# A change to a kernel

A Trainium2 kernel in raw Bass. Each change is traced through the code before it is run; then its result is given, and at the end why.

## The inputs

The reference program's inputs, by name, type and shape:

~~~text
x: float32 [8, 512, 256]
cond_256: float32 [8, 64]
L0_cond_q_right: float32 [4, 64]
L0_cond_spectral_gate: float32 [1, 1, 1, 64]
L0_ffn_W_in: float32 [256, 256]
L0_ffn_b_in: float32 [256]
L0_ffn_W_gate: float32 [256, 8]
L0_ffn_b_gate: float32 [8]
L0_ffn_W1: float32 [8, 256, 1024]
L0_ffn_b1: float32 [8, 1024]
L0_ffn_W2: float32 [8, 1024, 256]
L0_ffn_b2: float32 [8, 256]
L0_ffn_W_out: float32 [256, 256]
L0_ffn_b_out: float32 [256]
~~~

## The kernel

This version passes the check below.

~~~python
import concourse.bass as bass
from concourse import mybir
from contextlib import ExitStack
RMAX = bass.bass_isa.ReduceOp.max
def moe_program(nc, x, cond, q_right, gate, W_in, b_in, W_gate, b_gate, W1, b1, W2, b2, W_out, b_out, out):
    f32, f16, i32 = mybir.dt.float32, mybir.dt.float16, mybir.dt.int32
    ALU, ACT, AX = mybir.AluOpType, mybir.ActivationFunctionType, mybir.AxisListType
    P = 128
    N, D = x.shape
    E, _, F = W1.shape
    KD, KF = D // P, F // P
    NT = N // P
    K = 2
    TS = 256
    H = TS // P
    NTILE = (K * N + E * (TS - 1)) // TS
    NA = NTILE * H
    CH = D // 4
    NCOND = cond.shape[0]
    XG = 4
    OB = 8
    zbuf = nc.dram_tensor("z_by_token", (N, D), f32, kind="Internal").ap()
    ybuf = nc.dram_tensor("y_by_choice", (K * N + NTILE * TS, D), f32, kind="Internal").ap()
    ctx = ExitStack()
    with ctx:
        def sb(name, shape, dt):
            return ctx.enter_context(nc.sbuf_tensor(name, shape, dt))
        def sem(name):
            return ctx.enter_context(nc.semaphore(name))
        bank = [ctx.enter_context(nc.psum_tensor(f"bank{i}", [P, 512], f32)) for i in range(8)]
        FB = [bank[i] for i in (0, 1, 6, 7)]
        XB = [bank[i] for i in (2, 3)]
        YB = [bank[i] for i in (4, 5)]
        w1s = sb("w1s", [P, E, 2, KD, F], f16)
        w2s = sb("w2s", [P, E, 2, KF, D], f16)
        ident = sb("ident", [P, P], f32)
        ones = sb("ones", [P, P], f32)
        ones16 = sb("ones16", [P, P], f16)
        before = sb("before", [P, P], f16)
        mask = sb("mask", [P, CH], f32)
        iota_row = sb("iota_row", [P, P], f32)
        iota_e = sb("iota_e", [P, E], f32)
        choice_id = sb("choice_id", [P, K, NT], f32)
        pad_row = sb("pad_row", [P, NA], f32)
        scan_keep = sb("scan_keep", [P, E, NT], f32)
        qsrc = sb("qsrc", [P, 4 + NCOND + 1], f32)
        winr = sb("winr", [P, KD, D], f32)
        wgr = sb("wgr", [P, KD, E], f32)
        brow = sb("brow", [E * KF + KD, P], f32)
        bgr = sb("bgr", [1, E], f32)
        b2b = sb("b2b", [P, E, D], f32)
        boutb = sb("boutb", [P, D], f32)
        wout = sb("wout", [P, KD, D], f32)
        lq = sb("lq", [P, 4, 4], f32)
        rq = sb("rq", [P, 4, 4], f32)
        coef = sb("coef", [P, 4, 4], f32)
        ctmp = sb("ctmp", [P, 4, 4], f32)
        nrm = sb("nrm", [P, 8, 2], f32)
        qsq = sb("qsq", [P, 16], f32)
        binb = sb("binb", [P, D], f32)
        wg = sb("wg", [P, KD, E], f32)
        bT = sb("bT", [P, E * KF + KD], f32)
        bg = sb("bg", [P, E], f32)
        last1 = w1s[:, E - 1].bitcast(f32).rearrange("p l k f -> p (l k f)")
        last2 = w2s[:, E - 1].bitcast(f32).rearrange("p l k f -> p (l k f)")
        lg, pr, t3 = (last2[:, i * NT * E:(i + 1) * NT * E].rearrange("p (t e) -> p t e", t=NT) for i in range(3))
        oh = last2[:, 3 * NT * E:5 * NT * E].rearrange("p (k t e) -> p k t e", k=K, t=NT)
        tot, incl, sv = (last2[:, i * NT * E:(i + 1) * NT * E].rearrange("p (e t) -> p e t", e=E) for i in (5, 6, 7))
        ohb = w1s[:, E - 1].bitcast(f32).rearrange("p l k f -> p (l k f)").rearrange("p (s i c) -> p s i c", s=2, i=OB)
        oha = sb("oha", [P, 2, OB, NA], f32)
        rt = last1[:, 0:KD * D].rearrange("p (k d) -> p k d", k=KD)
        binrep = last1[:, 512:512 + KD * P].rearrange("p (k d) -> p k d", k=KD)
        xt_sb = last1[:, 1024:2048].rearrange("p (s t k c) -> p s t k c", s=2, t=2, k=KD)
        weff, wefft = (last2[:, i * KD * D:(i + 1) * KD * D].rearrange("p (k d) -> p k d", k=KD) for i in range(2))
        m16 = sb("m16", [P, E, NT], f16)
        mx = sb("mx", [P, 8, NT], f32)
        route = sb("route", [P, K, NT], f32)
        cnt = sb("cnt", [P, 6, E], f32)
        cnti = sb("cnti", [P, 2, E], i32)
        slot = sb("slot", [P, K, NT], f32)
        sloti = sb("sloti", [P, 3, K, NT], i32)
        slotab = sb("slotab", [P, 2, K, NT], f32)
        ptmp = sb("ptmp", [P, NA], f32)
        dst = sb("dst", [P, NA], i32)
        src = sb("src", [P, 2, NA], i32)
        tile_e = sb("tile_e", [1, NTILE], i32)
        te = sb("te", [1, 2, NTILE, E], f32)
        xss = sb("xss", [P, NT // 2], f32)
        xmax = sb("xmax", [P, 2], f32)
        wss = sb("wss", [P, E, 2], f32)
        bss = sb("bss", [P, E], f32)
        sq = sb("sq", [P, E, 2], f32)
        hw = sb("hw", [P, E, 2], i32)
        hk = sb("hk", [P, E, 2], i32)
        s12 = sb("s12", [P, E, 2], i32)
        sqo = sb("sqo", [P, 1 + E], f32)
        ho = sb("ho", [P, 1 + E], i32)
        sx = sb("sx", [P, 2], i32)
        hf = sb("hf", [P, 3, 1 + 2 * E], f32)
        kk = sb("kk", [P, 6, E], f32)
        cbits = sb("cbits", [P, 3, 2, E], i32)
        b1p = sb("b1p", [P, E, KF], f32)
        b1sq = sb("b1sq", [P, E, KF], f32)
        junk = sb("junk", [P, 2048], f16)
        zst = w1s[:, E - 2].bitcast(f32).rearrange("p l k f -> p (l k f)").rearrange("p (s c) -> p s c", s=4)
        zj = w2s[:, E - 2, 0].rearrange("p k d -> p (k d)")[:, 0:2 * D]
        RAW = KD * F
        region = sb("region", [P, 4 * RAW + 2 * XG * D], f32)
        raw1 = region[:, 0:2 * RAW].rearrange("p (s k f) -> p s k f", s=2, k=KD)
        raw2 = region[:, 2 * RAW:4 * RAW].rearrange("p (s k f) -> p s k f", s=2, k=KF)
        xin = region[:, 4 * RAW:4 * RAW + 2 * XG * D].rearrange("p (s t d) -> p s t d", s=2, t=XG)
        gx = region[:, 4 * RAW:4 * RAW + 2 * H * D].rearrange("p (s h d) -> p s h d", s=2, h=H)
        ysb = region[:, 4 * RAW + 2 * H * D:4 * RAW + 4 * H * D].rearrange("p (s h d) -> p s h d", s=2, h=H)
        midf = region[:, 0:KF * TS].rearrange("p (b c) -> p b c", b=4)
        xs = region[:, KF * TS:(KF + 2 * KD) * TS].bitcast(f16).rearrange("p (s l k t) -> p s l k t", s=2, l=2, k=KD)
        mids = region[:, (KF + 2 * KD) * TS:(3 * KF + 2 * KD) * TS].bitcast(f16).rearrange(
            "p (s l b c) -> p s l b c", s=2, l=2, b=4)
        CT = 2
        NS = NT // CT
        SL = 4
        fin = w1s[:].bitcast(f32).rearrange("p e l k f -> p (e l k f)")
        def fin_cut(at, n, pattern, **sizes):
            return fin[:, at * D:(at + n) * D].rearrange(pattern, **sizes)
        yin = fin_cut(0, SL * CT * K, "p (s t k d) -> p s t k d", s=SL, t=CT, k=K)
        xfin = fin_cut(16, SL * CT, "p (s t d) -> p s t d", s=SL, t=CT)
        xb = fin_cut(24, SL * CT, "p (s t d) -> p s t d", s=SL, t=CT)
        osb = fin_cut(32, SL * CT, "p (s t d) -> p s t d", s=SL, t=CT)
        ztok = fin_cut(40, 2 * CT, "p (s t d) -> p s t d", s=2, t=CT)
        y1r = fin_cut(44, 2 * CT, "p (s t d) -> p s t d", s=2, t=CT)
        zt = fin_cut(48, 2 * CT, "p (s t k c) -> p s t k c", s=2, t=CT, k=KD)
        s_q, s_win, s_small, s_late = sem("q_loaded"), sem("win_loaded"), sem("small_loaded"), sem("late_loaded")
        s_x = [sem(f"x_loaded{i}") for i in range(2)]
        s_w1 = [sem(f"w1_loaded{i}") for i in range(2)]
        s_w2 = [sem(f"w2_loaded{i}") for i in range(2)]
        s_const = sem("constants_ready")
        s_pc = sem("pool_chain")
        s_lr = sem("quaternion_tables_ready")
        s_dc = sem("dve_chain")
        s_ac = sem("act_chain")
        s_rep = sem("bias_replicas_ready")
        s_n2 = sem("norm_squares_ready")
        s_root = sem("norm_roots_ready")
        s_rt = sem("rotation_ready")
        s_btp = sem("biases_transposed")
        s_bt = sem("biases_copied")
        s_wep = sem("wefft_product")
        s_we = sem("wefft_copied")
        s_wgp = sem("gate_product")
        s_wg = sem("gate_copied")
        s_xtp = sem("x_transposed")
        s_xt = sem("xt_copied")
        s_zpr, s_zc, s_zsq = sem("z_and_logits_product"), sem("z_copied"), sem("z_squared")
        s_zst = [sem(f"z_stored{i}") for i in range(4)]
        s_ml = sem("logits_less_max")
        s_exp = sem("exp_ready")
        s_m = sem("choices_ready")
        s_rank = sem("ranks_product")
        s_ohe = sem("onehots_compared")
        s_oh = sem("onehots_ready")
        s_ohu = sem("onehots_used")
        s_ohp = sem("onehots_multiplied")
        s_idx = sem("slot_map_ready")
        s_xm = sem("z_norm_ready")
        s_xa = sem("z_norm_max_ready")
        s_sq1, s_sq2 = sem("w1_squared"), sem("w2_squared")
        s_sp, s_s = sem("norms_product"), sem("powers_ready")
        s_wh, s_wl = sem("weights_high"), sem("weights_low")
        s_bsq, s_bsp = sem("b1_squared"), sem("b1_norm_product")
        s_tab = sem("tables_ready")
        s_g = [sem(f"rows_gathered{i}") for i in range(2)]
        s_tp = sem("rows_transposed")
        s_xh, s_xl = sem("rows_high"), sem("rows_low")
        s_mp = sem("mid_product")
        s_mf = sem("mid_relu")
        s_mh, s_mq = sem("mid_high"), sem("mid_split")
        s_yp, s_ys = sem("y_product"), sem("y_ready")
        s_sc = [sem(f"rows_scattered{i}") for i in range(2)]
        s_yi = [sem(f"pairs_loaded{i}") for i in range(SL)]
        s_y1 = sem("first_choice_scaled")
        s_z = sem("choices_mixed")
        s_zp = sem("mix_transposed")
        s_zt = sem("mix_copied")
        s_op = sem("out_product")
        s_xb = sem("x_plus_bias")
        s_o = sem("out_ready")
        s_st = [sem(f"out_stored{i}") for i in range(SL)]
        block = ctx.enter_context(nc.Block())
        x_t = x.rearrange("(t p) d -> p t d", p=P)
        out_t = out.rearrange("(t p) d -> p t d", p=P)
        z_t = zbuf.rearrange("(t p) d -> p t d", p=P)
        y_t = ybuf[0:K * N, :].rearrange("(t p k) d -> p t k d", p=P, k=K)
        NG = NT // XG
        NB = NT * K // OB
        def quarter(e, i):
            if i < 2:
                return raw1[:, e % 2, i, :], w1s[:, e, 0, i, :], w1s[:, e, 1, i, :], s12[:, e, 0:1].bitcast(f32)
            k = slice((i - 2) * KF // 2, (i - 1) * KF // 2)
            return tuple(a.rearrange("p k d -> p (k d)") for a in (raw2[:, e % 2, k], w2s[:, e, 0, k], w2s[:, e, 1, k])
                         ) + (s12[:, e, 1:2].bitcast(f32),)
        def later(i, n):
            return not isinstance(i, int) or i >= n
        def tiles(eng, step):
            for a in range(4):
                step(a, a % 2, a // 2)
            with eng.Fori(2, NTILE // 2) as j:
                step(j * 2, 0, j)
                step(j * 2 + 1, 1, j)
            step(NTILE - 1, 0, NTILE // 2)
        def combine(eng, step):
            for i in range(SL):
                step(i, i, 0)
            with eng.Fori(1, NS // SL) as j:
                for q in range(SL):
                    step(j * SL + q, q, j)
        @block.sync
        def _(sp):
            for half in range(2):
                rows = slice(half * CH, (half + 1) * CH)
                with nc.allow_non_contiguous_dma(reason="a few hundred words, one per channel"):
                    sp.dma_start(qsrc[rows, 0:4], q_right.rearrange("c q -> q c")).then_inc(s_q, 16)
                    sp.dma_start(qsrc[rows, 4:4 + NCOND], cond.rearrange("c q -> q c")).then_inc(s_q, 16)
                    sp.dma_start(qsrc[rows, 4 + NCOND:5 + NCOND], gate.rearrange("c q -> q c")).then_inc(s_q, 16)
            sp.dma_start(winr[:], W_in.rearrange("(k p) n -> p k n", p=P)).then_inc(s_win, 16)
            sp.dma_start(binb[:], b_in.partition_broadcast(P)).then_inc(s_win, 16)
            sp.dma_start(wgr[:], W_gate.rearrange("(k p) n -> p k n", p=P)).then_inc(s_small, 16)
            sp.dma_start(brow[0:E * KF, :], b1.rearrange("e (c p) -> (e c) p", p=P)).then_inc(s_small, 16)
            sp.dma_start(brow[E * KF:E * KF + KD, :], b_in.rearrange("(k p) -> k p", p=P)).then_inc(s_small, 16)
            sp.dma_start(bgr[:], b_gate.rearrange("(a e) -> a e", a=1)).then_inc(s_small, 16)
            def load_x(g):
                if g >= 2:
                    sp.wait_ge(s_xtp, XG // 2 * (g - 1))
                sp.dma_start(xin[:, g % 2], x_t[:, g * XG:(g + 1) * XG, :]).then_inc(s_x[g % 2], 16)
            def load_w1(e):
                if e >= 2:
                    sp.wait_ge(s_wl, 4 * (e - 2) + 2)
                    sp.wait_ge(s_sq1, e - 1)
                sp.dma_start(raw1[:, e % 2], W1[e].rearrange("(k p) f -> p k f", p=P)).then_inc(s_w1[e % 2], 16)
            def load_w2(e):
                if e >= 2:
                    sp.wait_ge(s_sq2, e - 1)
                    sp.wait_ge(s_wl, 4 * (e - 1))
                sp.dma_start(raw2[:, e % 2], W2[e].rearrange("(k p) f -> p k f", p=P)).then_inc(s_w2[e % 2], 16)
            load_x(0)
            load_w1(0)
            load_w2(0)
            load_x(1)
            load_w1(1)
            load_w2(1)
            for g in range(2, NG):
                load_x(g)
                if g % 2 == 0:
                    load_w1(g // 2 + 1)
                    load_w2(g // 2 + 1)
            for e in range(NG // 2 + 1, E):
                load_w1(e)
                load_w2(e)
            sp.dma_start(wout[:], W_out.rearrange("(k p) n -> p k n", p=P)).then_inc(s_late, 16)
            sp.dma_start(b2b[:].rearrange("p e d -> p (e d)"),
                         b2.rearrange("e d -> (e d)").partition_broadcast(P)).then_inc(s_late, 16)
            sp.dma_start(boutb[:], b_out.partition_broadcast(P)).then_inc(s_late, 16)
            sp.wait_ge(s_sc[0], 16 * H * ((NTILE + 1) // 2))
            sp.wait_ge(s_sc[1], 16 * H * (NTILE // 2))
            def load(i, slot):
                if later(i, SL):
                    sp.wait_ge(s_z, i - (SL - 1))
                    sp.wait_ge(s_xb, i - (SL - 1))
                sp.dma_start(yin[:, slot], y_t[:, bass.ds(i * CT, CT)]).then_inc(s_yi[slot], 16)
                sp.dma_start(xfin[:, slot], x_t[:, bass.ds(i * CT, CT), :]).then_inc(s_yi[slot], 16)
            def store(i, slot):
                sp.wait_ge(s_o, i + 1)
                sp.dma_start(out_t[:, bass.ds(i * CT, CT), :], osb[:, slot]).then_inc(s_st[slot], 16)
            for i in range(SL):
                load(i, i)
            with sp.Fori(0, NS // SL - 1) as j:
                for q in range(SL):
                    load(j * SL + (q + SL), q)
                    store(j * SL + q, q)
            for i in range(NS - SL, NS):
                store(i, i % SL)
            for slot in range(SL):
                sp.wait_ge(s_st[slot], 16 * (NS // SL))
        @block.gpsimd
        def _(pool):
            chain = [0]
            def link(ins):
                chain[0] += 1
                ins.then_inc(s_pc, 1)
                pool.wait_ge(s_pc, chain[0])
            g = nc.gpsimd
            link(g.memset(ident[:], 0.0))
            g.affine_select(out=ident[:], in_=ident[:], compare_op=ALU.not_equal, fill=1.0, base=0,
                            pattern=[[-1, P]], channel_multiplier=1)
            link(g.memset(mask[:], 0.0))
            link(g.affine_select(out=mask[:], in_=mask[:], compare_op=ALU.not_equal, fill=1.0, base=0,
                                 pattern=[[-1, CH]], channel_multiplier=1))
            link(g.affine_select(out=mask[:], in_=mask[:], compare_op=ALU.not_equal, fill=1.0, base=-CH,
                                 pattern=[[-1, CH]], channel_multiplier=1))
            link(g.memset(before[:], 0.0))
            link(g.affine_select(out=before[:], in_=before[:], compare_op=ALU.is_ge, fill=1.0, base=0,
                                 pattern=[[-1, P]], channel_multiplier=1))
            g.memset(ones[:], 1.0)
            g.memset(ones16[:], 1.0)
            g.iota(iota_row[:], [[1, P]], base=0, channel_multiplier=0, allow_small_or_imprecise_dtypes=True)
            g.iota(iota_e[:], [[1, E]], base=-E, channel_multiplier=0, allow_small_or_imprecise_dtypes=True)
            g.iota(choice_id[:], [[1, K], [K * P, NT]], base=1, channel_multiplier=K,
                   allow_small_or_imprecise_dtypes=True)
            g.iota(pad_row[:], [[P, NA]], base=K * N + 1, channel_multiplier=1,
                   allow_small_or_imprecise_dtypes=True)
            link(g.memset(scan_keep[:], 1.0))
            g.memset(scan_keep[:, :, 0:1], 0.0).then_inc(s_const, 1)
            pool.wait_ge(s_q, 16 * 6)
            LQ = [[0, -1, -2, -3], [1, 0, -3, 2], [2, 3, 0, -1], [3, -2, 1, 0]]
            RQ = [[0, 1, 2, 3], [-1, 0, -3, 2], [-2, 3, 0, -1], [-3, -2, 1, 0]]
            for table, first, signs in ((lq, 4, LQ), (rq, 0, RQ)):
                for i in range(4):
                    for j in range(4):
                        q = signs[i][j]
                        last = g.tensor_scalar(table[:, i, j:j + 1], qsrc[:, first + abs(q):first + abs(q) + 1],
                                               -1.0 if q < 0 else 1.0, None, ALU.mult)
            last.then_inc(s_lr, 1)
            for i in range(NT // 2):
                pool.wait_ge(s_zc, i + 1)
                pool.dma_start(z_t[:, 2 * i:2 * i + 2, :], zst[:, i % 4].rearrange("p (t d) -> p t d", t=2)
                               ).then_inc(s_zst[i % 4], 16)
            pool.wait_ge(s_xm, 1)
            g.partition_all_reduce(xmax[:, 1:2], xmax[:, 0:1], P, RMAX).then_inc(s_xa, 1)
            for b in range(NB):
                pool.wait_ge(s_ohe, b + 1)
                k, t = divmod(b * OB, NT)
                g.tensor_tensor(oha[:, b % 2], oha[:, b % 2],
                                choice_id[:, k, t:t + OB].unsqueeze(2).to_broadcast([P, OB, NA]),
                                ALU.mult).then_inc(s_oh, 1)
            def gather(a):
                for h in range(H):
                    at = src[:, 1, a * H + h:a * H + h + 1]
                    g.indirect_dma_start(out=gx[:, a % 2, h, :], out_offset=None, in_=zbuf,
                                         in_offset=bass.IndirectOffsetOnAxis(ap=at, axis=0)).then_inc(s_g[a % 2], 16)
            def scatter(a):
                pool.wait_ge(s_ys, a + 1)
                for h in range(H):
                    at = dst[:, a * H + h:a * H + h + 1]
                    g.indirect_dma_start(out=ybuf, out_offset=bass.IndirectOffsetOnAxis(ap=at, axis=0),
                                         in_=ysb[:, a % 2, h, :], in_offset=None).then_inc(s_sc[a % 2], 16)
            pool.wait_ge(s_idx, 1)
            for q in range(4):
                pool.wait_ge(s_zst[q], 16 * (NT // 8))
            gather(0)
            gather(1)
            for a in range(NTILE):
                if a + 2 < NTILE:
                    pool.wait_ge(s_tp, a + 1)
                    gather(a + 2)
                if a:
                    scatter(a - 1)
            scatter(NTILE - 1)
            def add_bias(i, slot, j):
                pool.wait_ge(s_yi[slot], (j + 1) * 32)
                if later(i, SL):
                    pool.wait_ge(s_o, i - (SL - 1))
                g.tensor_tensor(xb[:, slot], xfin[:, slot], boutb[:].unsqueeze(1).to_broadcast([P, CT, D]),
                                ALU.add).then_inc(s_xb, 1)
            combine(pool, add_bias)
        @block.scalar
        def _(act):
            s = nc.scalar
            act.wait_ge(s_n2, 1)
            s.activation(nrm[:, 1, :], nrm[:, 0, :], ACT.Sqrt).then_inc(s_root, 1)
            def z_squares(i):
                act.wait_ge(s_zc, i + 1)
                if i:
                    act.wait_ge(s_zsq, i)
                s.activation(zj[:], zst[:, i % 4], ACT.Square, accum_out=xss[:, i:i + 1]).then_inc(s_zsq, 1)
            def w1_squares(e):
                act.wait_ge(s_w1[e % 2], 16 * (e // 2 + 1))
                if e:
                    act.wait_ge(s_sq2, e)
                s.activation(junk[:], raw1[:, e % 2].rearrange("p k f -> p (k f)"), ACT.Square,
                             accum_out=wss[:, e, 0:1]).then_inc(s_sq1, 1)
            def w2_squares(e):
                act.wait_ge(s_w2[e % 2], 16 * (e // 2 + 1))
                act.wait_ge(s_sq1, e + 1)
                s.activation(junk[:], raw2[:, e % 2].rearrange("p k f -> p (k f)"), ACT.Square,
                             accum_out=wss[:, e, 1:2]).then_inc(s_sq2, 1)
            def piece(e, i):
                if i == 0:
                    act.wait_ge(s_s, e + 1)
                    if e == E - 2:
                        for q in range(4):
                            act.wait_ge(s_zst[q], 16 * (NT // 8))
                raw, high, _, scale = quarter(e, i)
                s.activation(high, raw, ACT.Copy, scale=scale).then_inc(s_wh, 1)
                if i == 1 and e + 1 < E:
                    w1_squares(e + 1)
                if i == 2 and e + 1 < E:
                    w2_squares(e + 1)
            w1_squares(0)
            w2_squares(0)
            for i in range(4):
                piece(0, i)
            for g in range(NG):
                if g:
                    z_squares(2 * g - 1)
                z_squares(2 * g)
                for i in range(2):
                    piece(1 + g // 2, 2 * (g % 2) + i)
            z_squares(2 * NG - 1)
            piece(5, 0)
            act.wait_ge(s_ml, 1)
            s.activation(lg[:], t3[:], ACT.Exp).then_inc(s_exp, 1)
            for e in range(5, E):
                for i in range(1 if e == 5 else 0, 4):
                    if e == E - 1 and i == 0:
                        act.wait_ge(s_ohp, NB)
                    piece(e, i)
            act.wait_ge(s_tab, 1)
            def rows_high(a, par):
                act.wait_ge(s_tp, a + 1)
                s.activation(xs[:, par, 0].rearrange("p k t -> p (k t)"), XB[par][:], ACT.Copy,
                             scale=sx[:, 0:1].bitcast(f32)).then_inc(s_xh, 1)
            def tile(a, par, j):
                e = act.value_load(tile_e[0:1, bass.ds(a, 1)], min_val=0, max_val=E - 1)
                for b in range(4):
                    act.wait_ge(s_mp, a * 4 + (b + 1))
                    if later(a, 1):
                        act.wait_ge(s_mq, a * 4 + (b - 3))
                    for c in range(2):
                        m = s.activation(midf[:, b, c * TS:(c + 1) * TS], FB[b][:, c * TS:(c + 1) * TS], ACT.Relu,
                                         bias=b1p[:, bass.ds(e, 1), 2 * b + c:2 * b + c + 1].rearrange("p e c -> p (e c)"),
                                         scale=cbits[:, 0, 1, bass.ds(e, 1)].bitcast(f32))
                    m.then_inc(s_mf, 1)
                if not isinstance(a, int) or a < NTILE - 1:
                    rows_high(a + 1, 1 - par)
            rows_high(0, 0)
            tiles(act, tile)
            def copy_mix(i, par):
                act.wait_ge(s_zp, i + 1)
                if later(i, 2):
                    act.wait_ge(s_op, i - 1)
                s.activation(zt[:, par].rearrange("p t k c -> p (t k c)"), bank[par][:], ACT.Copy).then_inc(s_zt, 1)
            def scale_first(i, slot, j):
                act.wait_ge(s_yi[slot], (j + 1) * 32)
                if later(i, 2):
                    act.wait_ge(s_z, i - 1)
                for t in range(CT):
                    m = s.activation(y1r[:, slot % 2, t, :], yin[:, slot, t, 0, :], ACT.Copy,
                                     scale=route[:, 0, bass.ds(i * CT + t, 1)])
                m.then_inc(s_y1, 1)
                if later(i, 1):
                    copy_mix(i - 1, (slot + 1) % 2)
            combine(act, scale_first)
            copy_mix(NS - 1, (NS - 1) % 2)
        @block.vector
        def _(dve):
            v = nc.vector
            chain = [0]
            def link(ins):
                chain[0] += 1
                ins.then_inc(s_dc, 1)
                dve.wait_ge(s_dc, chain[0])
            def bc(ap, shape):
                return ap.to_broadcast(shape)
            dve.wait_ge(s_q, 16 * 6)
            link(v.tensor_tensor(qsq[:, 0:4 + NCOND], qsrc[:, 0:4 + NCOND], qsrc[:, 0:4 + NCOND], ALU.mult))
            v.tensor_reduce(nrm[:, 2, 0:1], qsq[:, 0:4], AX.X, ALU.add)
            link(v.tensor_reduce(nrm[:, 2, 1:2], qsq[:, 4:4 + NCOND], AX.X, ALU.add))
            v.tensor_scalar(nrm[:, 0, :], nrm[:, 2, :], 1e-8, None, ALU.add).then_inc(s_n2, 1)
            dve.wait_ge(s_lr, 1)
            for m in range(4):
                to = coef if m == 0 else ctmp
                link(v.tensor_tensor(to[:], bc(lq[:, :, m:m + 1], [P, 4, 4]), bc(rq[:, m:m + 1, :], [P, 4, 4]),
                                     ALU.mult))
                if m:
                    link(v.tensor_tensor(coef[:], coef[:], ctmp[:], ALU.add))
            dve.wait_ge(s_root, 1)
            link(v.reciprocal(nrm[:, 3, :], nrm[:, 1, :]))
            link(v.tensor_tensor(nrm[:, 4, :], nrm[:, 3, :], nrm[:, 0, :], ALU.mult))
            link(v.tensor_tensor(nrm[:, 5, :], nrm[:, 4, :], nrm[:, 1, :], ALU.add))
            link(v.tensor_scalar(nrm[:, 6, :], nrm[:, 5, :], 0.5, None, ALU.mult))
            link(v.reciprocal(nrm[:, 7, :], nrm[:, 6, :]))
            link(v.tensor_tensor(qsq[:, 12:13], nrm[:, 7, 0:1], nrm[:, 7, 1:2], ALU.mult))
            link(v.tensor_tensor(qsq[:, 13:14], qsq[:, 12:13], qsrc[:, 4 + NCOND:5 + NCOND], ALU.mult))
            link(v.tensor_scalar(coef[:], coef[:], qsq[:, 13:14], None, ALU.mult))
            dve.wait_ge(s_const, 1)
            for k in range(KD):
                for half in range(2):
                    rows = slice(half * CH, (half + 1) * CH)
                    for ci in range(4):
                        last = v.tensor_scalar(rt[rows, k, ci * CH:(ci + 1) * CH], mask[rows, :],
                                               coef[rows, 2 * k + half, ci:ci + 1], None, ALU.mult)
            last.then_inc(s_rt, 1)
            dve.wait_ge(s_btp, 1)
            v.tensor_copy(bT[:], bank[7][:, 0:E * KF + KD]).then_inc(s_bt, 1)
            dve.wait_ge(s_bt, 1)
            v.tensor_copy(binrep[:], bc(bT[:, E * KF:E * KF + KD].unsqueeze(2), [P, KD, P])).then_inc(s_rep, 1)
            def x_pair(i):
                dve.wait_ge(s_xtp, i + 1)
                if i >= 2:
                    dve.wait_ge(s_zpr, i - 1)
                v.tensor_copy(xt_sb[:, i % 2].rearrange("p t k c -> p (t k c)"), bank[4 + i % 2][:]).then_inc(s_xt, 1)
            def z_pair(i):
                dve.wait_ge(s_zpr, i + 1)
                if i >= 4:
                    dve.wait_ge(s_zst[i % 4], 16 * (i // 4))
                    dve.wait_ge(s_zsq, i - 3)
                v.tensor_tensor(zst[:, i % 4].rearrange("p (t d) -> p t d", t=2),
                                bank[i % 2][:].rearrange("p (t d) -> p t d", t=2),
                                bc(binb[:].unsqueeze(1), [P, 2, D]), ALU.add).then_inc(s_zc, 1)
            def powers(e):
                dve.wait_ge(s_sp, e + 1)
                link(v.tensor_copy(sq[:, e], bank[2][:, 2 * e:2 * e + 2]))
                link(v.tensor_scalar(hw[:, e], sq[:, e].bitcast(i32), 24, None, ALU.logical_shift_right))
                link(v.tensor_scalar(hk[:, e], hw[:, e], -1.0, 204.0, ALU.mult, ALU.add))
                v.tensor_scalar(s12[:, e], hk[:, e], 23, None, ALU.logical_shift_left).then_inc(s_s, 1)
                dve.wait_ge(s_s, e + 1)
            def piece(e, i):
                if i == 0:
                    powers(e)
                raw, high, low, scale = quarter(e, i)
                dve.wait_ge(s_wh, 4 * e + i + 1)
                v.scalar_tensor_tensor(low, raw, scale, high, ALU.mult, ALU.subtract).then_inc(s_wl, 1)
            x_pair(0)
            x_pair(1)
            for i in range(4):
                piece(0, i)
            dve.wait_ge(s_wep, 1)
            v.tensor_copy(weff.rearrange("p k d -> p (k d)"), bank[1][:])
            v.tensor_copy(wefft.rearrange("p k d -> p (k d)"), bank[6][:]).then_inc(s_we, 1)
            dve.wait_ge(s_wgp, 1)
            v.tensor_copy(wg[:].rearrange("p k e -> p (k e)"), bank[3][:, 0:KD * E])
            v.tensor_copy(bg[:], bank[3][:, 64:64 + E]).then_inc(s_wg, 1)
            for g in range(NG):
                if g:
                    x_pair(2 * g)
                    z_pair(2 * g - 1)
                    x_pair(2 * g + 1)
                z_pair(2 * g)
                for i in range(2):
                    piece(1 + g // 2, 2 * (g % 2) + i)
            z_pair(2 * NG - 1)
            T3 = [P, NT, E]
            def col(i):
                return mx[:, i, :]
            def wide(i):
                return bc(mx[:, i, :].unsqueeze(2), T3)
            def ie():
                return bc(iota_e[:].unsqueeze(1), T3)
            dve.wait_ge(s_zsq, NT // 2)
            v.tensor_reduce(xmax[:, 0:1], xss[:], AX.X, ALU.max).then_inc(s_xm, 1)
            dve.wait_ge(s_zpr, NT // 2)
            dve.wait_ge(s_wg, 1)
            link(v.tensor_tensor(lg[:], bank[6][:, 0:NT * E].rearrange("p (t e) -> p t e", t=NT),
                                 bc(bg[:].unsqueeze(1), T3), ALU.add))
            link(v.tensor_reduce(col(0), lg[:], AX.X, ALU.max))
            v.tensor_tensor(t3[:], lg[:], wide(0), ALU.subtract).then_inc(s_ml, 1)
            piece(5, 0)
            dve.wait_ge(s_exp, 1)
            link(v.tensor_reduce(col(1), lg[:], AX.X, ALU.add))
            link(v.reciprocal(col(2), col(1)))
            link(v.tensor_tensor(pr[:], lg[:], wide(2), ALU.mult))
            for k in range(K):
                link(v.tensor_reduce(col(3 + k), pr[:], AX.X, ALU.max))
                link(v.tensor_tensor(t3[:], pr[:], wide(3 + k), ALU.is_equal))
                link(v.tensor_tensor(t3[:], t3[:], ie(), ALU.mult))
                link(v.tensor_reduce(col(5), t3[:], AX.X, ALU.min))
                link(v.tensor_tensor(oh[:, k], ie(), wide(5), ALU.is_equal))
                if k == 0:
                    link(v.scalar_tensor_tensor(pr[:], oh[:, 0], -2.0, pr[:], ALU.mult, ALU.add))
            v.tensor_tensor(m16[:].rearrange("p e t -> p t e"), oh[:, 0], oh[:, 1], ALU.add).then_inc(s_m, 1)
            piece(5, 1)
            link(v.tensor_tensor(col(5), col(3), col(4), ALU.add))
            link(v.reciprocal(col(6), col(5)))
            link(v.tensor_tensor(route[:], mx[:, 3:5, :], bc(mx[:, 6:7, :], [P, K, NT]), ALU.mult))
            dve.wait_ge(s_rank, 1)
            rk = bank[4][:].rearrange("p (s e t) -> p s e t", s=2, e=E)
            link(v.tensor_copy(tot[:], rk[:, 1]))
            link(v.tensor_tensor_scan(incl[:].rearrange("p e t -> p (e t)"), scan_keep[:].rearrange("p e t -> p (e t)"),
                                      tot[:].rearrange("p e t -> p (e t)"), 0.0, ALU.mult, ALU.add))
            link(v.tensor_scalar(cnti[:, 0, :], incl[:, :, NT - 1], float(TS - 1), None, ALU.add))
            link(v.tensor_scalar(cnti[:, 1, :], cnti[:, 0, :], TS.bit_length() - 1, None, ALU.logical_shift_right))
            link(v.tensor_copy(cnt[:, 0, :], cnti[:, 1, :]))
            link(v.tensor_tensor_scan(cnt[:, 1, :], ones[:, 0:E], cnt[:, 0, :], 0.0, ALU.mult, ALU.add))
            link(v.tensor_tensor(cnt[:, 2, :], cnt[:, 1, :], cnt[:, 0, :], ALU.subtract))
            link(v.tensor_scalar(cnt[:, 3, :], cnt[:, 2, :], float(TS), None, ALU.mult))
            link(v.tensor_tensor(sv[:], incl[:], tot[:], ALU.subtract))
            link(v.tensor_tensor(sv[:], sv[:], rk[:, 0], ALU.add))
            link(v.tensor_tensor(sv[:], sv[:], bc(cnt[:, 3, :].unsqueeze(2), [P, E, NT]), ALU.add))
            for k in range(K):
                link(v.tensor_tensor(t3[:], oh[:, k], sv[:].rearrange("p e t -> p t e"), ALU.mult))
                link(v.tensor_reduce(slot[:, k, :], t3[:], AX.X, ALU.add))
            piece(5, 2)
            link(v.tensor_copy(sloti[:, 0], slot[:]))
            link(v.tensor_scalar(sloti[:, 1], sloti[:, 0], P.bit_length() - 1, None, ALU.logical_shift_right))
            link(v.tensor_scalar(sloti[:, 2], sloti[:, 0], P - 1, None, ALU.bitwise_and))
            link(v.tensor_copy(slotab[:], sloti[:, 1:3]))
            piece(5, 3)
            for b in range(NB):
                k, t = divmod(b * OB, NT)
                if b >= 2:
                    dve.wait_ge(s_ohp, b - 1)
                v.tensor_tensor(oha[:, b % 2], iota_row[:, 0:NA].unsqueeze(1).to_broadcast([P, OB, NA]),
                                slotab[:, 0, k, t:t + OB].unsqueeze(2).to_broadcast([P, OB, NA]),
                                ALU.is_equal).then_inc(s_ohe, 1)
                v.tensor_tensor(ohb[:, b % 2], iota_row[:].unsqueeze(1).to_broadcast([P, OB, P]),
                                slotab[:, 1, k, t:t + OB].unsqueeze(2).to_broadcast([P, OB, P]),
                                ALU.is_equal).then_inc(s_ohu, 1)
                if b % 2:
                    piece(6, b // 2)
            link(v.tensor_tensor(te[:, 0], bc(iota_row[0:1, 0:NTILE].unsqueeze(2), [1, NTILE, E]),
                                 bc(cnt[0:1, 1, :].unsqueeze(1), [1, NTILE, E]), ALU.is_ge))
            link(v.tensor_reduce(te[:, 1, :, 0], te[:, 0], AX.X, ALU.add))
            link(v.tensor_scalar(tile_e[:], te[:, 1, :, 0], float(E - 1), None, ALU.min))
            dve.wait_ge(s_ohp, NB)
            dmap = bank[7][:, 0:NA]
            link(v.scalar_tensor_tensor(ptmp[:], dmap, 0.0, pad_row[:], ALU.is_equal, ALU.mult))
            link(v.scalar_tensor_tensor(dst[:], dmap, -1.0, ptmp[:], ALU.add, ALU.add))
            link(v.tensor_scalar(src[:, 0, :], dmap, -1.0, 0.0, ALU.add, ALU.max))
            v.tensor_scalar(src[:, 1, :], src[:, 0, :], K.bit_length() - 1, None,
                            ALU.logical_shift_right).then_inc(s_idx, 1)
            for i in range(4):
                piece(7, i)
            link(v.tensor_tensor(b1sq[:].rearrange("p e c -> p (e c)"), bT[:, 0:E * KF], bT[:, 0:E * KF], ALU.mult))
            v.tensor_reduce(bss[:], b1sq[:], AX.X, ALU.add).then_inc(s_bsq, 1)
            dve.wait_ge(s_xa, 1)
            v.tensor_copy(sqo[:, 0:1], xmax[:, 1:2])
            dve.wait_ge(s_bsp, 1)
            link(v.tensor_copy(sqo[:, 1:1 + E], bank[2][:, 32:32 + E]))
            link(v.tensor_scalar(ho[:], sqo[:].bitcast(i32), 24, None, ALU.logical_shift_right))
            link(v.tensor_scalar(sx[:, 1:2], ho[:, 0:1], -1.0, 204.0, ALU.mult, ALU.add))
            link(v.tensor_scalar(sx[:, 0:1], sx[:, 1:2], 23, None, ALU.logical_shift_left))
            link(v.tensor_copy(hf[:, 0, 0:1 + E], ho[:]))
            link(v.tensor_copy(hf[:, 1, 0:2 * E], hw[:].rearrange("p e q -> p (e q)")))
            hx, hb = hf[:, 0, 0:1], hf[:, 0, 1:1 + E]
            h12 = hf[:, 1, 0:2 * E].rearrange("p (e q) -> p q e", q=2)
            link(v.tensor_scalar(kk[:, 0, :], h12[:, 0, :], hx, -62.0, ALU.add, ALU.add))
            link(v.tensor_tensor(kk[:, 1, :], kk[:, 0, :], hb, ALU.max))
            link(v.tensor_scalar(kk[:, 2, :], kk[:, 1, :], -1.0, 76.0, ALU.mult, ALU.add))
            link(v.tensor_tensor(kk[:, 3, :], kk[:, 2, :], h12[:, 0, :], ALU.add))
            link(v.tensor_scalar(kk[:, 3, :], kk[:, 3, :], hx, 127.0 - 154.0, ALU.add, ALU.add))
            link(v.tensor_tensor(kk[:, 4, :], h12[:, 1, :], kk[:, 2, :], ALU.subtract))
            link(v.tensor_scalar(kk[:, 4, :], kk[:, 4, :], 127.0 - 77.0, None, ALU.add))
            link(v.tensor_scalar(kk[:, 5, :], kk[:, 2, :], 127.0, None, ALU.add))
            link(v.tensor_scalar(cbits[:, :, 0, :], kk[:, 3:6, :], 1.0, 254.0, ALU.max, ALU.min))
            link(v.tensor_scalar(cbits[:, :, 1, :], cbits[:, :, 0, :], 23, None, ALU.logical_shift_left))
            dve.wait_ge(s_wl, 4 * E)
            dve.wait_ge(s_late, 16 * 3)
            v.tensor_tensor(b1p[:], bT[:, 0:E * KF].rearrange("p (e c) -> p e c", e=E), bc(cbits[:, 2, 1, :].bitcast(f32).unsqueeze(2), [P, E, KF]),
                            ALU.mult).then_inc(s_tab, 1)
            def rows_low(a, par):
                dve.wait_ge(s_xh, a + 1)
                v.scalar_tensor_tensor(xs[:, par, 1].rearrange("p k t -> p (k t)"), XB[par][:],
                                       sx[:, 0:1].bitcast(f32), xs[:, par, 0].rearrange("p k t -> p (k t)"),
                                       ALU.mult, ALU.subtract).then_inc(s_xl, 1)
            def y_out(a, par, before):
                e = dve.value_load(tile_e[0:1, bass.ds(a, 1)], min_val=0, max_val=E - 1)
                dve.wait_ge(s_yp, a + 1)
                if later(a, 2):
                    dve.wait_ge(s_sc[par], before * (16 * H))
                for h in range(H):
                    last = v.scalar_tensor_tensor(ysb[:, par, h, :], YB[par][:, h * D:(h + 1) * D],
                                                  cbits[:, 1, 1, bass.ds(e, 1)].bitcast(f32),
                                                  b2b[:, bass.ds(e, 1), :].rearrange("p e d -> p (e d)"),
                                                  ALU.mult, ALU.add)
                last.then_inc(s_ys, 1)
            def tile(a, par, j):
                for b in range(4):
                    dve.wait_ge(s_mf, a * 4 + (b + 1))
                    v.tensor_copy(mids[:, par, 0, b, :], midf[:, b, :]).then_inc(s_mh, 1)
                    dve.wait_ge(s_mh, a * 4 + (b + 1))
                    v.tensor_tensor(mids[:, par, 1, b, :], midf[:, b, :], mids[:, par, 0, b, :],
                                    ALU.subtract).then_inc(s_mq, 1)
                if not isinstance(a, int) or a < NTILE - 1:
                    rows_low(a + 1, 1 - par)
                if later(a, 1):
                    y_out(a - 1, 1 - par, j if par else j - 1)
            rows_low(0, 0)
            tiles(dve, tile)
            y_out(NTILE - 1, 0, NTILE // 2)
            def finish(i, slot, j):
                dve.wait_ge(s_op, i + 1)
                dve.wait_ge(s_xb, i + 1)
                if later(i, SL):
                    dve.wait_ge(s_st[slot], j * 16)
                v.tensor_tensor(osb[:, slot].rearrange("p t d -> p (t d)"), bank[2 + slot % 2][:],
                                xb[:, slot].rearrange("p t d -> p (t d)"), ALU.add).then_inc(s_o, 1)
            def mix(i, slot, j):
                dve.wait_ge(s_yi[slot], (j + 1) * 32)
                dve.wait_ge(s_y1, i + 1)
                if later(i, 2):
                    dve.wait_ge(s_zp, i - 1)
                for t in range(CT):
                    last = v.scalar_tensor_tensor(ztok[:, slot % 2, t, :], yin[:, slot, t, 1, :],
                                                  route[:, 1, bass.ds(i * CT + t, 1)], y1r[:, slot % 2, t, :],
                                                  ALU.mult, ALU.add)
                last.then_inc(s_z, 1)
                if later(i, 1):
                    finish(i - 1, (slot - 1) % SL, j if slot else j - 1)
            combine(dve, mix)
            finish(NS - 1, SL - 1, NS // SL - 1)
        @block.tensor
        def _(pe):
            mm, tr = nc.tensor.matmul, nc.tensor.transpose
            NR = E * KF + KD
            pe.wait_ge(s_const, 1)
            pe.wait_ge(s_small, 16 * 4)
            tr(bank[7][:, 0:NR], brow[:], ident[0:NR, 0:NR]).then_inc(s_btp, 1)
            def x_pair(i):
                g = 2 * i // XG
                pe.wait_ge(s_x[g % 2], 16 * (g // 2 + 1))
                if i >= 2:
                    pe.wait_ge(s_xt, i - 1)
                for t in range(2):
                    for k in range(KD):
                        last = tr(bank[4 + i % 2][:, (t * KD + k) * P:(t * KD + k + 1) * P],
                                  xin[:, g % 2, (2 * i + t) % XG, k * P:(k + 1) * P], ident[:])
                last.then_inc(s_xtp, 1)
            def norms(e):
                pe.wait_ge(s_sq2, e + 1)
                if e:
                    pe.wait_ge(s_s, e)
                mm(bank[2][:, 2 * e:2 * e + 2], ones[:], wss[:, e], start=True, stop=True).then_inc(s_sp, 1)
            def z_pair(i):
                pe.wait_ge(s_xt, i + 1)
                if i >= 2:
                    pe.wait_ge(s_zc, i - 1)
                for t in range(2):
                    for k in range(KD):
                        mm(bank[6][:, (2 * i + t) * E:(2 * i + t + 1) * E], xt_sb[:, i % 2, t, k, :],
                           wg[:, k, :], start=(k == 0), stop=(k == KD - 1))
                for t in range(2):
                    for k in range(KD):
                        last = mm(bank[i % 2][:, t * D:(t + 1) * D], xt_sb[:, i % 2, t, k, :], weff[:, k, :],
                                  start=(k == 0), stop=(k == KD - 1))
                last.then_inc(s_zpr, 1)
            x_pair(0)
            x_pair(1)
            norms(0)
            pe.wait_ge(s_rt, 1)
            pe.wait_ge(s_win, 16 * 2)
            for ki in range(KD):
                for kj in range(KD):
                    mm(bank[1][:, ki * D:(ki + 1) * D], rt[:, kj, ki * P:(ki + 1) * P], winr[:, kj, :],
                       start=(kj == 0), stop=(kj == KD - 1))
            for kd in range(KD):
                for kj in range(KD):
                    last = mm(bank[6][:, kd * D:(kd + 1) * D], winr[:, kj, kd * P:(kd + 1) * P], rt[:, kj, :],
                              start=(kj == 0), stop=(kj == KD - 1))
            last.then_inc(s_wep, 1)
            pe.wait_ge(s_we, 1)
            for ki in range(KD):
                for kd in range(KD):
                    mm(bank[3][:, ki * E:(ki + 1) * E], wefft[:, kd, ki * P:(ki + 1) * P], wgr[:, kd, :],
                       start=(kd == 0), stop=(kd == KD - 1))
            pe.wait_ge(s_rep, 1)
            for kd in range(KD):
                mm(bank[3][:, 64:64 + E], binrep[:, kd, :], wgr[:, kd, :], start=(kd == 0), stop=False)
            mm(bank[3][:, 64:64 + E], ones[0:1, :], bgr[:], start=False, stop=True).then_inc(s_wgp, 1)
            pe.wait_ge(s_wg, 1)
            for g in range(NG):
                if g:
                    x_pair(2 * g)
                    z_pair(2 * g - 1)
                    x_pair(2 * g + 1)
                z_pair(2 * g)
                if g % 2 == 0:
                    norms(1 + g // 2)
            z_pair(2 * NG - 1)
            norms(5)
            pe.wait_ge(s_m, 1)
            m_et = m16[:].rearrange("p e t -> p (e t)")
            mm(bank[4][:, 0:E * NT], before[:], m_et, start=True, stop=True)
            mm(bank[4][:, E * NT:2 * E * NT], ones16[:], m_et, start=True, stop=True).then_inc(s_rank, 1)
            norms(6)
            for b in range(NB):
                pe.wait_ge(s_oh, b + 1)
                pe.wait_ge(s_ohu, b + 1)
                for q in range(OB):
                    last = mm(bank[7][:, 0:NA], ohb[:, b % 2, q, :], oha[:, b % 2, q, :],
                              start=(b == 0 and q == 0), stop=(b == NB - 1 and q == OB - 1))
                last.then_inc(s_ohp, 1)
            norms(7)
            pe.wait_ge(s_bsq, 1)
            pe.wait_ge(s_s, E)
            mm(bank[2][:, 32:32 + E], ones[:], bss[:], start=True, stop=True).then_inc(s_bsp, 1)
            pe.wait_ge(s_tab, 1)
            def rows_t(a, par, j):
                pe.wait_ge(s_g[par], (j + 1) * (16 * H))
                if later(a, 2):
                    pe.wait_ge(s_xl, a - 1)
                for k in range(KD):
                    for h in range(H):
                        last = tr(XB[par][:, k * TS + h * P:k * TS + (h + 1) * P], gx[:, par, h, k * P:(k + 1) * P],
                                  ident[:])
                last.then_inc(s_tp, 1)
            def w1_at(e, l, k, c):
                return w1s[:, bass.ds(e, 1), l, k, c * P:(c + 1) * P].rearrange("p e f -> p (e f)")
            def w2_at(e, l, c):
                return w2s[:, bass.ds(e, 1), l, c, :].rearrange("p e f -> p (e f)")
            def first_layer(a, par, e):
                pe.wait_ge(s_xl, a + 1)
                for b in range(4):
                    if later(a, 1):
                        pe.wait_ge(s_mf, a * 4 + (b - 3))
                    for c in range(2):
                        o = FB[b][:, c * TS:(c + 1) * TS]
                        for k in range(KD):
                            w = w1_at(e, 0, k, 2 * b + c)
                            mm(o, w, xs[:, par, 0, k, :], start=(k == 0), stop=False)
                            mm(o, w, xs[:, par, 1, k, :], start=False, stop=False)
                            last = mm(o, w1_at(e, 1, k, 2 * b + c), xs[:, par, 0, k, :], start=False,
                                      stop=(k == KD - 1))
                    last.then_inc(s_mp, 1)
            def second_layer(a, par, e):
                if later(a, 2):
                    pe.wait_ge(s_ys, a - 1)
                for b in range(4):
                    pe.wait_ge(s_mq, a * 4 + (b + 1))
                    for c in range(2):
                        f = 2 * b + c
                        for l, w in ((0, 0), (1, 0), (0, 1)):
                            for h in range(H):
                                last = mm(YB[par][:, h * D:(h + 1) * D],
                                          mids[:, par, l, b, c * TS + h * P:c * TS + (h + 1) * P], w2_at(e, w, f),
                                          start=(f == 0 and l == 0 and w == 0 and h == 0),
                                          stop=(f == KF - 1 and w == 1), skip_group_check=True)
                last.then_inc(s_yp, 1)
            def expert(a):
                return pe.value_load(tile_e[0:1, bass.ds(a, 1)], min_val=0, max_val=E - 1)
            def tile(a, par, j):
                first_layer(a, par, expert(a))
                if not isinstance(a, int) or a < NTILE - 1:
                    rows_t(a + 1, 1 - par, j + par)
                if later(a, 1):
                    second_layer(a - 1, 1 - par, expert(a - 1))
            rows_t(0, 0, 0)
            tiles(pe, tile)
            second_layer(NTILE - 1, 0, expert(NTILE - 1))
            def project(i, par):
                pe.wait_ge(s_zt, i + 1)
                if later(i, 2):
                    pe.wait_ge(s_o, i - 1)
                for t in range(CT):
                    for k in range(KD):
                        last = mm(bank[2 + par][:, t * D:(t + 1) * D], zt[:, par, t, k, :], wout[:, k, :],
                                  start=(k == 0), stop=(k == KD - 1))
                last.then_inc(s_op, 1)
            def mix_t(i, slot, j):
                pe.wait_ge(s_z, i + 1)
                if later(i, 2):
                    pe.wait_ge(s_zt, i - 1)
                for t in range(CT):
                    for k in range(KD):
                        last = tr(bank[slot % 2][:, (t * KD + k) * P:(t * KD + k + 1) * P],
                                  ztok[:, slot % 2, t, k * P:(k + 1) * P], ident[:])
                last.then_inc(s_zp, 1)
                if later(i, 1):
                    project(i - 1, (slot + 1) % 2)
            combine(pe, mix_t)
            project(NS - 1, (NS - 1) % 2)
_ARGS = ['x', 'cond_256', 'L0_cond_q_right', 'L0_cond_spectral_gate', 'L0_ffn_W_in', 'L0_ffn_b_in', 'L0_ffn_W_gate',
         'L0_ffn_b_gate', 'L0_ffn_W1', 'L0_ffn_b1', 'L0_ffn_W2', 'L0_ffn_b2', 'L0_ffn_W_out', 'L0_ffn_b_out']
def kernel(**inputs):
    import numpy as _np
    import concourse.bacc as _bacc
    from concourse import mybir as _mybir
    from concourse.bass_utils import run_bass_kernel_spmd as _run
    nc = _bacc.Bacc("TRN2", target_bir_lowering=False, num_devices=1)
    arrays, args = {}, []
    for name in _ARGS:
        a = _np.ascontiguousarray(inputs[name])
        if name == 'x':
            a = a.reshape(-1, a.shape[-1])
        if name == 'L0_cond_spectral_gate':
            a = a.reshape(1, -1)
        arrays[f"in_{name}"] = a
        args.append(nc.dram_tensor(f"in_{name}", a.shape, _mybir.dt.from_np(a.dtype), kind="ExternalInput").ap())
    shape = _np.shape(inputs['x'])
    out = nc.dram_tensor("out_0", (shape[0] * shape[1], shape[2]), _mybir.dt.float32, kind="ExternalOutput").ap()
    moe_program(nc, *args, out)
    r = _run(nc, [arrays], core_ids=[0])
    return r.results[0]["out_0"].reshape(shape)
~~~

## The check

Each version is built for the chip and then run in the instruction-level simulator with its race detector on. The run must end, and the outputs must be finite and agree with the reference within bounds. A version can fail by a data race, a semaphore race, a deadlock, NaN or inf, wrong values, a read of memory that it has not written, or a refusal by the build. The simulator fills memory that was never written with NaN and refuses most reads of bytes that still belong to an earlier tile. The race detector takes semaphore waits and drains, with what follows from them, as order. Queue order serves between TensorE's matmuls and transposes, except in the row-tile case below; on another engine it does not order a compute instruction's write after an earlier compute instruction's read, whatever the distance. It also counts as data races, when nothing orders them, two engines on one PSUM bank and 32-partition quadrant, reads included; two matmuls from different row tiles of one tiling mode into one bank and quadrant; and two Pool instructions in which different Q7 cores both read or both write the same 16 partitions, the cores being counted from each operand's start partition. A wait on an engine's compute instruction covers its earlier compute instructions. Most reads of SBUF or PSUM bytes last written under another tensor's name are refused, padding included.

## Change 1, to the kernel above

~~~diff
--- before.py
+++ after.py
@@ -397,13 +397,11 @@
             w2_squares(0)
             for i in range(4):
                 piece(0, i)
-            for g in range(NG):
-                if g:
-                    z_squares(2 * g - 1)
-                z_squares(2 * g)
-                for i in range(2):
-                    piece(1 + g // 2, 2 * (g % 2) + i)
-            z_squares(2 * NG - 1)
+            for i in range(NT // 2):
+                piece(1 + i // 4, i % 4)
+                if i:
+                    z_squares(i - 1)
+            z_squares(NT // 2 - 1)
             piece(5, 0)
             act.wait_ge(s_ml, 1)
             s.activation(lg[:], t3[:], ACT.Exp).then_inc(s_exp, 1)
@@ -513,13 +511,12 @@
                 v.tensor_scalar(s12[:, e], hk[:, e], 23, None, ALU.logical_shift_left).then_inc(s_s, 1)
                 dve.wait_ge(s_s, e + 1)
             def piece(e, i):
-                if i == 0:
-                    powers(e)
                 raw, high, low, scale = quarter(e, i)
                 dve.wait_ge(s_wh, 4 * e + i + 1)
                 v.scalar_tensor_tensor(low, raw, scale, high, ALU.mult, ALU.subtract).then_inc(s_wl, 1)
             x_pair(0)
             x_pair(1)
+            powers(0)
             for i in range(4):
                 piece(0, i)
             dve.wait_ge(s_wep, 1)
@@ -528,15 +525,14 @@
             dve.wait_ge(s_wgp, 1)
             v.tensor_copy(wg[:].rearrange("p k e -> p (k e)"), bank[3][:, 0:KD * E])
             v.tensor_copy(bg[:], bank[3][:, 64:64 + E]).then_inc(s_wg, 1)
-            for g in range(NG):
-                if g:
-                    x_pair(2 * g)
-                    z_pair(2 * g - 1)
-                    x_pair(2 * g + 1)
-                z_pair(2 * g)
-                for i in range(2):
-                    piece(1 + g // 2, 2 * (g % 2) + i)
-            z_pair(2 * NG - 1)
+            powers(1)
+            for i in range(NT // 2):
+                if 1 <= i < NT // 2 - 1:
+                    x_pair(i + 1)
+                piece(1 + i // 4, i % 4)
+                z_pair(i)
+                if i % 4 == 3:
+                    powers(2 + i // 4)
             T3 = [P, NT, E]
             def col(i):
                 return mx[:, i, :]
@@ -593,6 +589,7 @@
             link(v.tensor_scalar(sloti[:, 2], sloti[:, 0], P - 1, None, ALU.bitwise_and))
             link(v.tensor_copy(slotab[:], sloti[:, 1:3]))
             piece(5, 3)
+            powers(6)
             for b in range(NB):
                 k, t = divmod(b * OB, NT)
                 if b >= 2:
@@ -605,6 +602,7 @@
                                 ALU.is_equal).then_inc(s_ohu, 1)
                 if b % 2:
                     piece(6, b // 2)
+            powers(7)
             link(v.tensor_tensor(te[:, 0], bc(iota_row[0:1, 0:NTILE].unsqueeze(2), [1, NTILE, E]),
                                  bc(cnt[0:1, 1, :].unsqueeze(1), [1, NTILE, E]), ALU.is_ge))
             link(v.tensor_reduce(te[:, 1, :, 0], te[:, 0], AX.X, ALU.add))
@@ -755,16 +753,13 @@
                 mm(bank[3][:, 64:64 + E], binrep[:, kd, :], wgr[:, kd, :], start=(kd == 0), stop=False)
             mm(bank[3][:, 64:64 + E], ones[0:1, :], bgr[:], start=False, stop=True).then_inc(s_wgp, 1)
             pe.wait_ge(s_wg, 1)
-            for g in range(NG):
-                if g:
-                    x_pair(2 * g)
-                    z_pair(2 * g - 1)
-                    x_pair(2 * g + 1)
-                z_pair(2 * g)
-                if g % 2 == 0:
-                    norms(1 + g // 2)
-            z_pair(2 * NG - 1)
-            norms(5)
+            norms(1)
+            for i in range(NT // 2):
+                if 1 <= i < NT // 2 - 1:
+                    x_pair(i + 1)
+                z_pair(i)
+                if i % 4 == 3:
+                    norms(2 + i // 4)
             pe.wait_ge(s_m, 1)
             m_et = m16[:].rearrange("p e t -> p (e t)")
             mm(bank[4][:, 0:E * NT], before[:], m_et, start=True, stop=True)
~~~

### Trace

**Step 1. The hunks in order.**
- ACT main loop: 16 iterations of `piece(1 + i // 4, i % 4)` then `z_squares(i - 1)`, with `z_squares(NT // 2 - 1)` after. Touches `zst`, `zj`, `xss`, `w1s`/`w2s` highs, `s_wh`, `s_zsq`, `s_sq1`, `s_sq2`.
- DVE `piece`: loses `powers(e)`. `powers(0)` is placed after `x_pair(1)`.
- DVE loop: `powers(1)`, then x_pair, piece, z_pair, and `powers(2 + i // 4)` on every fourth trip. Bank 2, `sq`, `hw`, `hk`, `s12`, `s_s`.
- DVE: `powers(6)` before the one-hot loop, `powers(7)` after it.
- PE loop: `norms(1)` before it, `norms(2 + i // 4)` inside it. Banks 0, 1, 2, 4, 5, 6, and `s_sp`.

**Step 2. Sizes.** `rk = bank[4][:].rearrange(... s=2, e=E)` fills 512 columns. With E = 8 (pieces run 0 to 7), NT = 32. `bank[i % 2]` viewed as `t=2` by D gives D = 256, KD = 2. So NG = 8, there are 16 pairs, and NB = 64/8 = 8. The old loop issued 16 pieces (experts 1 to 4), and so does the new one: i = 0 gives (1,0), i = 7 gives (2,3), i = 15 gives (4,3).

**Step 3. Is each power computed once, before its piece?** DVE calls powers 0, then 1. Inside the loop, i = 3, 7, 11, 15 give 2, 3, 4, 5, followed by 6 and 7. Piece (2,0) is at i = 4, after powers(2) at i = 3. Piece (5,0) follows i = 15. Piece (6,0) is at b = 1, after powers(6), and piece (7,0) follows powers(7). Each `powers` ends in `dve.wait_ge(s_s, e + 1)`, so DVE's own read of `s12` is covered. ACT's read is covered by `act.wait_ge(s_s, e + 1)` at i == 0.

**Step 4. Bank 2 between PE and DVE.** PE calls norms 0, 1, then 2 to 5 at the same trips, 6 after the rank product, and 7 after the one-hots. `norms(e)` waits `s_s >= e`, which follows the bank 2 read in powers(e-1) through the `link` chain. DVE reads only after `s_sp >= e + 1`. Accesses strictly alternate, so there is no bank conflict. Each product writes its own columns, and earlier values were already copied when `start=True` clears the bits.

**Step 5. Can the start-up block?** norms(1) waits `s_sq2 >= 2`. That is w2_squares(1), inside ACT piece(0,2), which needs only `s_s >= 1` and the second W2 load. The SP queue issues load_w2(1) with no wait. powers(0) needs norms(0), which PE issues after x_pair(0) and x_pair(1). DVE has served both by then. DVE powers(1) follows the `s_wg` increment that PE awaits before norms(1). Nothing circles here.

**Step 6. First trips.** i = 0: ACT piece(1,0) has `s_s` = 2. DVE waits `s_wh >= 5`, then z_pair(0) waits `s_zpr >= 1`. PE z_pair(0) needs only `s_xt >= 1`.
i = 1: PE and DVE both run x_pair(2), and its group 1 is loaded. ACT piece(1,1) runs w1_squares(2), whose load stands behind load_x(2) (`s_xtp >= 2`) and `s_wl >= 2`, both met. ACT then runs z_squares(0), needing `s_zc >= 1`, which DVE gave at i = 0.
i = 2: load_w2(2) needs `s_wl >= 4`, met by expert 0.
i = 3: norms(2) needs `s_sq2 >= 3`, given by ACT at i = 2.

**Step 7. Does DVE's piece before z_pair close a cycle with ACT?** At trip i, DVE waits for ACT's piece i. Before that piece, ACT's last z_squares is i-2, needing `s_zc >= i-1`, given by DVE z_pair(i-2). At i = 7 this is z_squares(5), and z_pair(5) is done. The DVE side's z_pair(7) needs `s_zsq >= 4`, i.e. z_squares(3), issued at ACT trip 4. Both point backwards, so ACT and DVE cannot hold each other.

**Step 8. The SP queue, being in order, is the likeliest blocker.**
- load_x(3): `s_xtp >= 4`, x_pair(3) at i = 2; used by x_pair(6) at i = 5.
- load_x(4): `s_xtp >= 6`, i = 4. load_w1(3) behind it: `s_wl >= 6`, met at i = 1; used by ACT at i = 5.
- load_w2(3): `s_wl >= 8`, i = 3; used at i = 6. norms(3) at i = 7 follows.
- load_x(5): `s_xtp >= 8`, i = 6; used at i = 9.
- load_x(6): `s_xtp >= 10`, i = 8. load_w1(4): `s_wl >= 10`, i = 5; used at i = 9.
- load_w2(4): `s_wl >= 12`, i = 7; used at i = 10. load_x(7): `s_xtp >= 12`, i = 10; used at i = 13.
- load_w1(5): `s_wl >= 14`, i = 9; used at i = 13. load_w2(5): `s_wl >= 16`, i = 11; used at i = 14. norms(5) at i = 15 needs `s_sq2 >= 6`.

Every need is met by an earlier trip.

**Step 9. Transposed x slots.** PE and DVE share the bound `1 <= i < NT // 2 - 1`, so x_pair covers 2 to 15 on both. DVE x_pair(i+1) waits `s_zpr >= i`, so z_pair(i-1) has finished with `xt_sb[(i+1) % 2]`. PE x_pair(i+1) waits `s_xt >= i`, which frees its bank among 4 and 5. z_pair(15) needs `s_xt >= 16`, from i = 14. Banks 0 and 1 remain guarded by `s_zc >= i-1`.

**Step 10. `zst` and `zj`.** z_pair(4) rewrites slot 0 after `s_zst[0] >= 16` and `s_zsq >= 1`. The next store on that semaphore is issued only after z_pair(4), so the wait cannot be met by it. z_squares(i) rewrites `zj` after `s_zsq >= i`.

**Step 11. Does the early powers(6) let ACT overwrite live aliases?** Piece (6,0) writes `w1s[:, 6]`, the home of `zst`. ACT first waits all four `s_zst`. Its own z_squares(15) is ordered by `dve.wait_ge(s_zsq, NT // 2)`, before `s_ml` and before powers(6). That chain also covers `zj` in `w2s[:, 6]`.

**Step 12. The tail.** norms(6) needs w2_squares(7th count) in ACT piece(5,2); load_w2(6) needs `s_wl >= 20`, the end of expert 4. PE issues norms(6) before any `s_oh` wait, so DVE's powers(6) ahead of the one-hots is served. norms(7) follows the last one-hot product and needs w2_squares(7) in piece(6,2); load_w2(7) needs `s_wl >= 24`, from piece(5,3). DVE reaches powers(7) having issued all one-hots, and Pool needs only `s_ohe`. ACT piece(7,0) waits `s_ohp` NB before touching `w1s[:, 7]`, where `ohb` lives. The DVE lines now after powers(7) (`te`, `dst`, `src`) use neither `last1` nor `last2`.

**Step 13. `lg` over `weff`.** `lg` and `pr` overlap `weff` in `w2s[:, 7]`. DVE writes `lg` only after `dve.wait_ge(s_zpr, NT // 2)`, past every reader. No operand or engine is new, so build legality is unchanged.

**Step 14. Weighing.** No place fails. The riskiest new access is powers(e) reading bank 2 away from its piece, closed by `pe.wait_ge(s_s, e)` with `dve.wait_ge(s_sp, e + 1)`. The riskiest progress point is the in-order SP queue, closed by the counts of step 8. The forecast is a pass.

Verdict before the run: it passes the check (chance of passing: 95 in 100).

### Result

The version passed the check.

## Why change 1 passed

A near version deadlocked:

~~~text
DeadlockException: Deadlock detected!
simulate(): machine quiescent with 39 timeline(s) still parked — deadlock:
  core 0 I-1924: parked on SemWait { wait: SyncWait { sync_type: semaphore, id: 147, ant_name: Some("norms_product"), wait_mode: sem_ge_imm, wait_value: Some(2), wait_reg: None }, receive_overhead_ns: 7 }
  core 0 I-2835: parked on SemWait { wait: SyncWait { sync_type: semaphore, id: 122, ant_name: Some("wefft_copied"), wait_mode: sem_ge_imm, wait_value: Some(1), wait_reg: None }, receive_overhead_ns: 29 }
[cut]
~~~

From that version to this one:

~~~diff
--- before.py
+++ after.py
@@ -520,5 +520,4 @@
             for i in range(4):
                 piece(0, i)
-            powers(1)
             dve.wait_ge(s_wep, 1)
             v.tensor_copy(weff.rearrange("p k d -> p (k d)"), bank[1][:])
@@ -527,4 +526,5 @@
             v.tensor_copy(wg[:].rearrange("p k e -> p (k e)"), bank[3][:, 0:KD * E])
             v.tensor_copy(bg[:], bank[3][:, 64:64 + E]).then_inc(s_wg, 1)
+            powers(1)
             for i in range(NT // 2):
                 if 1 <= i < NT // 2 - 1:
~~~

The easiest place to break is the placement of `powers(1)` in the DVE queue. It starts with `dve.wait_ge(s_sp, e + 1)`, here `s_sp >= 2`. The second increment comes from PE's `norms(1)`, which stands after `pe.wait_ge(s_we, 1)` and `pe.wait_ge(s_wg, 1)`. Only DVE meets those waits, through the copies ending in `.then_inc(s_we, 1)` and `.then_inc(s_wg, 1)`. In this version both copies precede `powers(1)`, so PE reaches `norms(1)`.

The near version put `powers(1)` before `dve.wait_ge(s_wep, 1)`. DVE then waited for a product that PE had not issued, and PE waited for copies queued behind DVE's wait. The message shows both ends: a wait on `norms_product` for 2 and one on `wefft_copied` for 1. It names no engine, but the code fits only DVE and PE.

Inside the loops the rest holds because PE and DVE take `x_pair`, `z_pair` and `norms`/`powers` in matching order. `pe.wait_ge(s_s, e)` keeps PE off bank 2 until DVE has read the previous norms. ACT's `z_squares(i - 1)` follows its piece, so its waits point to earlier DVE work.

The deciding rule comes from the code and the message: a wait must not stand ahead, in one queue, of the increment that its producer needs.

On a chip. No chip run of this version is shown, and a pass in the simulator leaves that open.

The trace in hindsight. The forecast was right, and by the real cause. Step 5 decided it: "DVE powers(1) follows the `s_wg` increment that PE awaits before norms(1)" is what the near version lacks, though there the wait on `s_we` is met first.

Step 5 has one false count of conditions: w2_squares(1) "needs only `s_s >= 1` and the second W2 load". It also waits `s_sq1 >= 2`, given by `w1_squares(1)` in ACT's piece(0,1), which needs the second W1 load. `load_w1(1)` has no wait, so the conclusion stands.

The thresholds and trips of steps 6 to 10 and 12 recount as written. The pass settles, for the simulator, the doubts on the SP queue and on the `zst` and `zj` aliases.

To carry over. When a helper that waits on another engine is moved within an in-order queue, list the waits in front of its producer on that engine, and check that every increment meeting them is issued before the helper's new place.
